# A change to a kernel

A Trainium2 kernel in Tile. Each change is traced through the code before it is run; then its result is given, and at the end why.

## The inputs

From the reference program:

~~~python
kernel_name = 'mk_seq_preln_d1_jaxref_r4_95ad8f'
~~~

The reference program's inputs, by name, type and shape:

~~~text
L0_attn_hidden_states: float32 [1, 2048, 512]
L0_attn_Wq: float32 [512, 512]
L0_attn_Wk: float32 [512, 512]
L0_attn_Wv: float32 [512, 512]
L0_attn_Wb: float32 [512, 8]
L0_attn_conv_q: float32 [512, 4]
L0_attn_conv_k: float32 [512, 4]
L0_attn_conv_v: float32 [512, 4]
L0_attn_norm_w: float32 [64]
L0_attn_Wo: float32 [512, 512]
L0_ffn_gate_w: float32 [16, 512]
L0_ffn_expert_up_w: float32 [16, 704, 512]
L0_ffn_expert_down_w: float32 [16, 512, 352]
L0_ffn_shared_up_w: float32 [1408, 512]
L0_ffn_shared_down_w: float32 [512, 704]
~~~

## The kernel

This version passes the check below. Parts that the changes do not touch are left out, as marked.

~~~python
from contextlib import ExitStack, nullcontext
import numpy as np
import concourse.bass as bass
import concourse.tile as tile
from concourse import mybir
from concourse._compat import with_exitstack
F32 = mybir.dt.float32
F32R = mybir.dt.float32r
I32 = mybir.dt.int32
AF = mybir.ActivationFunctionType
ALU = mybir.AluOpType
AX = mybir.AxisListType
P = 128
T = 2048
D = 512
KC = D // P
H = 8
DH = 64
NTAP = 4
NCHUNK = T // P
TS = 512
CPS = TS // P
NSTEP = T // TS
B = 32
NB = P // B
NE = 16
NG = 4
EPG = NE // NG
TOPG = 2
TOPK = 4
F = 352
NSH = 2
NU = 80
# ... lines 34 to 40 stand in the diff
WUP = KC * 2 * F
WLEN = WUP + 3 * D
def constants():
    i = np.arange(P)[:, None]
    j = np.arange(P)[None, :]
    index = np.where(j < NCHUNK, i + P * j, i)
# ... lines 47 to 49 left out
    row = np.concatenate([before(NG), before(NE), P * np.arange(NCHUNK), P * (2 * np.arange(NCHUNK // 2) + 1),
                          np.arange(NE), 1 + np.arange(TOPK)])
    row = np.broadcast_to(row.astype(np.float32), (P, row.size))
    return np.ascontiguousarray(big), np.ascontiguousarray(row)
def side(*gens):
    live = [[g, 0, n] for g, n in gens]
    while live:
        x = min(live, key=lambda x: (x[1] + 1) / x[2])
        try:
            next(x[0])
# ... lines 60 to 63 left out
def run(*gens):
    for _ in side(*gens):
        pass
def take(g, n):
    for _ in range(n):
        if next(g, run) is run:
            return
        yield
def late(g, n):
    for _ in range(n):
# ... lines 74 to 78 left out
class Router:
    def __init__(self, ctx, tc, bank, cb, crow, lgs, dids):
        self.tc, self.nc, self.bank, self.dids = tc, tc.nc, bank, dids
        nc = tc.nc
        self.keep = ctx.enter_context(tc.tile_pool(name="rkeep", bufs=1, reuse_waits="tile"))
        self.tmp = ctx.enter_context(tc.tile_pool(name="rtmp", bufs=1, reuse_waits="tile"))
        self.ident, self.ustrict, self.ones, index = (cb[:, i, :] for i in range(4))
        self.part = index[:, NCHUNK:NCHUNK + 1]
        keep = self.keep
        cd = keep.tile([P, crow.shape[1]], F32, name="cd")
        nc.sync.dma_start(out=cd, in_=crow)
        rows, o = [], 0
        for n in (NG * NG, NE * NE, NCHUNK, NCHUNK // 2, NE, TOPK):
            rows.append(cd[:, o:o + n])
            o += n
        self.lt_g, self.lt_e, self.c_step, self.c_pair, self.c_e, self.c_k = rows
        self.lgs = lgs
        self.sel = keep.tile([P, NCHUNK, NE], F32, name="sel")
        self.rank = keep.tile([P, NCHUNK, NE], F32, name="rank")
# ... lines 98 to 103 stand in the diff
        nc.vector.tensor_scalar(self.region, self.c_e, float(T), None, ALU.mult)
        self.tok32 = keep.tile([P, NCHUNK], I32, name="tok32")
        nc.vector.tensor_copy(self.tok32, index[:, 0:NCHUNK])
        zero = self.tmp.tile([P, NE * T // P], I32, tag="first", name="zero")
# ... lines 108 to 114 stand in the diff
        nc, ct = self.nc, vals.shape[1]
        full = [P, ct, n, n]
        other = vals.unsqueeze(2).broadcast_to(full)
        own = vals.unsqueeze(3).broadcast_to(full)
        gt = self.tmp.tile(full, F32, tag="first", name="gt")
        nc.vector.tensor_tensor(gt, other, own, ALU.is_gt)
        eq = self.tmp.tile(full, F32, tag="equal", name="eq")
        nc.vector.tensor_tensor(eq, other, own, ALU.is_equal)
        lt = lt.rearrange("p (a b) -> p a b", a=n).unsqueeze(1).broadcast_to(full)
        nc.vector.tensor_tensor(eq, eq, lt, ALU.mult)
        nc.vector.tensor_tensor(gt, gt, eq, ALU.add)
        rank = self.small(name, [ct, n])
        nc.vector.tensor_reduce(rank, gt, AX.X, ALU.add)
        nc.vector.tensor_scalar(rank, rank, keep - 0.5, None, ALU.is_lt)
        return rank
    def which(self, c0, ct):
        k4 = [P, ct, TOPK, NE]
        is_k = self.tmp.tile(k4, F32, tag="is_k", name="is_k")
        self.nc.vector.tensor_tensor(is_k, self.nth[:, c0:c0 + ct, :].unsqueeze(2).broadcast_to(k4),
                                     self.c_k.unsqueeze(1).unsqueeze(3).broadcast_to(k4), ALU.is_equal)
        return is_k
    def route(self, c0, ct):
        nc, tc = self.nc, self.tc
        cc = slice(c0, c0 + ct)
        full = [P, ct, NE]
        lg = self.lgs[:, cc, :]
        lg_g = lg.rearrange("p c (g e) -> p c g e", g=NG)
        def each(v):
            return v.unsqueeze(2).broadcast_to(full)
        mx = self.small("gmx", [ct])
        nc.vector.tensor_reduce(mx, lg, AX.X, ALU.max)
        ex = self.small("gex", [ct, NE])
        nc.vector.tensor_tensor(ex, lg, each(mx), ALU.subtract)
        nc.scalar.activation(ex, ex, AF.Exp)
        gm = self.small("ggm", [ct, NG])
        nc.vector.tensor_reduce(gm, lg_g, AX.X, ALU.max)
        gsel = self.first(gm, NG, TOPG, self.lt_g, "gsel")
        gneg = self.small("gneg", [ct, NG])
        nc.vector.tensor_scalar(gneg, gsel, 1.0, 3e38, ALU.subtract, ALU.mult)
        ml = self.small("gml", [ct, NE])
        ml_g = ml.rearrange("p c (g e) -> p c g e", g=NG)
        nc.vector.tensor_tensor(ml_g, lg_g, gsel.unsqueeze(3).broadcast_to([P, ct, NG, EPG]), ALU.mult)
        nc.vector.tensor_tensor(ml_g, ml_g, gneg.unsqueeze(3).broadcast_to([P, ct, NG, EPG]), ALU.add)
        yield
        s = self.first(ml, NE, TOPK, self.lt_e, "esel")
        sel = self.sel[:, cc, :]
        nc.vector.tensor_copy(sel, s)
        yield
        ps = self.bank("rank")[:, 0:ct * NE].rearrange("p (c e) -> p c e", c=ct)
        for i in range(ct):
            c = c0 + i
            nc.tensor.matmul(ps[:, i, :], self.ustrict, self.sel[:, c, :], start=True, stop=(c == 0))
            if c:
# ... lines 168 to 176 stand in the diff
            dst = self.small("cum", [ct, NE])
            nc.vector.tensor_copy(dst[:, :, 0:step], src[:, :, 0:step])
            nc.vector.tensor_tensor(dst[:, :, step:], src[:, :, step:], src[:, :, 0:NE - step], ALU.add)
            src, step = dst, 2 * step
        nc.vector.tensor_tensor(self.nth[:, cc, :], src, sel, ALU.mult)
        k4 = [P, ct, TOPK, NE]
        is_k = self.which(c0, ct)
        rank = self.rank[:, cc, :]
        nc.vector.tensor_copy(rank, ps)
        pos = self.small("pos", [ct, NE])
        nc.vector.tensor_tensor(pos, rank, self.region.unsqueeze(1).broadcast_to(full), ALU.add)
        by_k = self.tmp.tile(k4, F32, tag="equal", name="by_k")
# ... lines 189 to 205 stand in the diff
        nc.vector.reciprocal(zs, zs)
        nc.vector.tensor_tensor(ex, ex, each(zs), ALU.mult)
        nc.vector.tensor_tensor(ex, ex, sel, ALU.mult)
        ws = self.small("gws", [ct])
        nc.vector.tensor_reduce(ws, ex, AX.X, ALU.add)
        nc.vector.tensor_scalar(ws, ws, 1e-20, None, ALU.add)
        nc.vector.reciprocal(ws, ws)
        nc.vector.tensor_tensor(ex, ex, each(ws), ALU.mult)
        by_k = self.tmp.tile(k4, F32, tag="equal", name="by_k2")
# ... lines 215 to 220 stand in the diff
        nc.tensor.matmul(pt[:, 0:NE], self.ones, self.csum, start=True, stop=True)
        tot = self.small("tot", [NE])
        nc.vector.tensor_copy(tot, pt[:, 0:NE])
        def table(n):
            return self.tmp.tile([P, NE, n], F32, tag="first", name="table")
        def steps(cst, n, name):
            t = table(n)
            nc.vector.tensor_tensor(t, tot.unsqueeze(2).broadcast_to([P, NE, n]),
                                    cst.unsqueeze(1).broadcast_to([P, NE, n]), ALU.is_gt)
            r = self.small(name, [NE])
            nc.vector.tensor_reduce(r, t, AX.X, ALU.add)
            return r
        def before(v, name):
            t = table(NE)
            nc.vector.tensor_tensor(t, self.lt_e.rearrange("p (a b) -> p a b", a=NE),
                                    v.unsqueeze(1).broadcast_to([P, NE, NE]), ALU.mult)
            r = self.small(name, [NE])
            nc.vector.tensor_reduce(r, t, AX.X, ALU.add)
            return r
        def new(name, a, b, op):
# ... lines 241 to 246 left out
        units = steps(self.c_step, NCHUNK, "units")
        pairs = steps(self.c_pair, NCHUNK // 2, "pairs")
# ... lines 249 to 257 left out
        two = new("two", pairs, 2.0, ALU.mult)
        lo = new("ulo", pb, 2.0, ALU.mult)
        hi = new("uhi", lo, two, ALU.add)
# ... lines 261 to 264 left out
        nc.vector.tensor_scalar(a, lo, self.part, None, ALU.is_le)
        b = self.small("ub", [NE])
        nc.vector.tensor_scalar(b, hi, self.part, None, ALU.is_gt)
        nc.vector.tensor_tensor(a, a, b, ALU.mult)
        nc.vector.tensor_scalar(b, own, self.part, None, ALU.is_equal)
        at = new("at", self.c_e, float(T // P), ALU.mult)
        in_pair = new("inp", at, lo, ALU.subtract)
        nc.vector.tensor_scalar(in_pair, in_pair, self.part, None, ALU.add)
        nc.vector.tensor_tensor(in_pair, in_pair, a, ALU.mult)
        alone = new("alone", at, two, ALU.add)
# ... lines 275 to 279 left out
        nc.vector.tensor_reduce(ue, a, AX.X, ALU.add)
        ur = self.small("ur", [1])
        nc.vector.tensor_reduce(ur, in_pair, AX.X, ALU.add)
        ur32 = self.tmp.tile([P, 1], I32, name="ur32")
        nc.vector.tensor_copy(ur32, ur)
        pe = self.bank("ue")
        nc.tensor.matmul(pe[0:1, 0:P], ue, self.ident, start=True, stop=True)
        nc.vector.tensor_copy(self.exp32, pe[0:1, 0:P])
        ids = self.tmp.tile([P, P], I32, tag="ids", name="ids")
        nc.gpsimd.indirect_dma_start(
            out=ids, out_offset=None, in_=self.dids.rearrange("(a b) o -> a (b o)", b=P),
            in_offset=bass.IndirectOffsetOnAxis(ap=ur32, axis=0))
        idf = self.tmp.tile([P, P], F32, tag="idf", name="idf")
        nc.vector.tensor_copy(idf, ids)
        pi = self.bank("ids")
# ... lines 295 to 297 left out
    def places(self):
        nc = self.nc
        pb, pairs, su = self.end
        full = [P, NCHUNK, NE]
# ... lines 302 to 310 left out
        pos = self.tmp.tile(full, F32, tag="first", name="pos")
# ... lines 312 to 316 left out
        place = self.small("placey", [NCHUNK, TOPK])
# ... lines 318 to 324 left out
class Experts:
    LOAD = 3
    NPIECE = 8
    def __init__(self, ctx, tc, bank, router, x1d, x2d, xn2d, xn2td, ys, wexp, wsh, out):
        self.tc, self.nc, self.bank, self.router = tc, tc.nc, bank, router
        self.x1d, self.x2d, self.xn2d, self.xn2td, self.ys = x1d, x2d, xn2d, xn2td, ys
        self.wexp, self.wsh, self.out = wexp, wsh, out
        self.m2 = ctx.enter_context(tc.tile_pool(name="m2", bufs=2, reuse_waits="tile"))
        self.m3 = ctx.enter_context(tc.tile_pool(name="m3", bufs=3, reuse_waits="tile"))
# ... lines 334 to 342 left out
    def weights(self, pool, ups, downs, ahead, src):
# ... lines 344 to 353 left out
        for _ in range(ahead - 1):
# ... lines 355 to 358 left out
        for tag, bufs, n in (("up", ups, WUP), ("down", downs, WLEN - WUP)):
            hi = pool.tile([P, n], F32R, tag=tag + "h", name=tag + "h", bufs=bufs)
            lo = pool.tile([P, n], F32R, tag=tag + "l", name=tag + "l", bufs=bufs)
# ... lines 362 to 373 left out
    def split(self, src, n, name):
        hi = self.m3.tile([P, n, P], F32R, tag=name + "h", name=name + "h")
        lo = self.m3.tile([P, n, P], F32R, tag=name + "l", name=name + "l")
# ... lines 377 to 383 left out
    def up_proj(self, unit, w):
        nc = self.nc
        gu = self.bank("gu", 2).rearrange("p (n f) -> p n f", n=2)[:, :, 0:F]
        for k in range(KC):
            for i, (xp, wp) in enumerate(self.products(unit.x, w, k)):
                for n in range(2):
                    c0 = k * 2 * F + n * F
# ... lines 391 to 413 left out
    def combined(self, c, acc, y):
        nc, r = self.nc, self.router
        for k in range(TOPK):
            yk = self.yk_pool.tile([P, D], F32, tag="yk", name="yk", bufs=6)
            nc.gpsimd.indirect_dma_start(
                out=yk, out_offset=None, in_=self.ys,
                in_offset=bass.IndirectOffsetOnAxis(ap=r.pos32[:, c, k:k + 1], axis=0))
# ... lines 421 to 423 left out
    def pipeline(self, slots):
        units = [(u, n) for n, (_, us) in enumerate(slots) for u in us]
        coming = None
        def fetch(n):
            g = slots[n][0]()
            next(g)
            return n, g
        def on(c):
            got = next(c[1], None)
            if got is not None:
                self.w[c[0]] = got
            return got is not None
        coming = fetch(0)
        while on(coming):
# ... lines 438 to 441 left out
        def load(upto):
            nonlocal loaded
            while loaded < min(upto, N) and units[loaded][1] < self.open:
# ... lines 445 to 449 left out
        for i in range(N + 2):
            n = units[i][1] if i < N else None
            if i < N:
                if coming is not None and n == coming[0]:
                    while on(coming):
# ... lines 455 to 457 left out
                if coming is None and n + 1 < min(self.open, len(slots)):
                    coming = fetch(n + 1)
# ... lines 460 to 471 left out
            if i < N and coming is not None:
                left = 2 if i + 1 < N and units[i + 1][1] == n else 1
                for _ in range(self.NPIECE // left):
                    on(coming)
            yield
class Shared:
    def __init__(self, m, c, last):
        self.m, self.c, self.last = m, c, last
        self.tok = slice(c * P, (c + 1) * P)
    def load(self):
        self.xt = self.m.m3.tile([P, KC, P], F32, tag="xin", name="xt")
        self.m.nc.sync.dma_start(out=self.xt, in_=self.m.xn2td[self.c])
    def enter(self):
        self.x = self.m.split(self.xt, KC, "x")
    def ready(self):
        self.acc = self.m.m3.tile([P, D], F32, tag="acc", name="acc")
        self.m.nc.sync.dma_start(out=self.acc, in_=(self.m.x2d if self.last else self.m.x1d)[self.tok, :])
    def leave(self):
        if self.last:
            self.m.combined(self.c, self.acc, self.y)
        else:
            self.m.nc.vector.tensor_tensor(self.acc, self.acc, self.y, ALU.add)
            self.m.nc.sync.dma_start(out=self.m.x2d[self.tok, :], in_=self.acc)
class Routed:
    def __init__(self, m, u):
        self.m, self.u = m, u
    def load(self):
        m = self.m
        self.xu = m.m3.tile([P, D], F32, tag="xin", name="xu")
        m.nc.gpsimd.indirect_dma_start(
            out=self.xu, out_offset=None, in_=m.xn2d,
            in_offset=bass.IndirectOffsetOnAxis(ap=m.router.idx32[:, self.u:self.u + 1], axis=0))
    def enter(self):
        self.x = self.m.turned(self.xu, KC, "x")
    def ready(self):
        pass
    def leave(self):
        yo = self.m.m2.tile([P, D], F32, tag="yo", name="yo")
        self.m.nc.scalar.copy(yo, self.y)
# ... lines 511 to 517 stand in the diff
    def share(pool, **kinds):
        for kind, (bufs, names) in kinds.items():
            for n in names.split():
                banks[n] = pool, kind, bufs
    def bank(name, n=1):
        pool, kind, bufs = banks[name]
        return pool.tile([P, n * 512], F32, tag=kind, name=name, bufs=bufs)
    psr_scope, psa_scope, psm_scope, psc_scope, psg_scope = (ExitStack() for _ in range(5))
    psr = psr_scope.enter_context(tc.tile_pool(name="psr", bufs=1, space=PSUM))
    share(psr, state=(1, "ks w t s rank"))
# ... lines 528 to 534 stand in the diff
    rec = rec_scope.enter_context(tc.tile_pool(name="rec", bufs=1, side="right", reuse_waits="tile"))
    proj = proj_scope.enter_context(tc.tile_pool(name="proj", bufs=2, side="right", reuse_waits="tile"))
    post = post_scope.enter_context(tc.tile_pool(name="post", bufs=2, reuse_waits="tile"))
    fs = post_scope.enter_context(tc.tile_pool(name="fs", bufs=1, reuse_waits="tile"))
    x_sb = {}
    def load_x(s):
        for c in range(s * CPS, (s + 1) * CPS):
            x_sb[c] = proj.tile([P, D], F32, tag="x", name="x", bufs=CPS + 1)
# ... lines 543 to 549 left out
    nhalf = const.tile([P, H], F32, name="nhalf")
    half = const.tile([P, H], F32, name="half")
    nc.gpsimd.memset(nhalf, -0.5)
    nc.gpsimd.memset(half, 0.5)
    d2 = const.tile([P, NCHUNK, H], F32, name="d2")
    ak = const.tile([P, NCHUNK, H], F32, name="ak")
    lgs = const.tile([P, NCHUNK, NE], F32, name="lgs")
    hist = proj.tile([P, 3, KC, NTAP - 1], F32, name="hist", bufs=1)
    nc.gpsimd.memset(hist, 0.0)
    def halves(src, hi, lo):
        nc.scalar.copy(hi, src)
        nc.vector.tensor_tensor(lo, src, hi.bitcast(F32), ALU.subtract)
    w_parts = {}
    def split_weights(n):
        hi = proj.tile([P, KC, D], F32R, tag="whi", name="whi", bufs=3)
        lo = proj.tile([P, KC, D], F32R, tag="wlo", name="wlo", bufs=3)
        w_parts[n] = hi, lo
        for k in range(KC):
            raw = proj.tile([P, D], F32, tag="q", name="wraw")
# ... lines 569 to 579 stand in the diff
            nc.tensor.transpose(ps[:, k, :], src[:, k * P:(k + 1) * P], ident)
        return ps
    def moments(src, ve, name):
        st = small.tile([P, 6], F32, tag="st", name="st")
        nc.vector.bn_stats(st, src)
        mv = small.tile([P, 2], F32, tag=name, name="mv", bufs=5)
        nc.vector.bn_aggr(mv, st)
        nc.vector.tensor_scalar(ve, mv[:, 1:2], 1e-5, None, ALU.add)
        return mv
    def normed(s):
        for c in range(s * CPS, (s + 1) * CPS):
            ve = small.tile([P, 1], F32, name="ve")
            mv = moments(x_sb[c], ve, "mv")
            rs = small.tile([P, 1], F32, name="rs")
            nc.gpsimd.tensor_tensor(rs, ve, nhalf[:, 0:1], ALU.pow)
            nc.vector.tensor_scalar(x_sb[c], x_sb[c], mv[:, 0:1], rs, ALU.subtract, ALU.mult)
            yield
    xps = {}
    def enter(s):
        xp = xps[s] = proj.tile([P, 2, KC, TS], F32R, tag="xp", name="xp")
        for i in range(CPS):
            tok = slice(i * P, (i + 1) * P)
            halves(turned(x_sb.pop(s * CPS + i), "xt"), xp[:, 0, :, tok], xp[:, 1, :, tok])
# ... lines 603 to 605 left out
    def mixed(s, n, b, dest):
        ps = bank("proj")
        blk = slice(b * P, (b + 1) * P)
        hi, lo = w_parts[n]
        xp = xps[s]
        for k in range(KC):
            for i, (w, part) in enumerate(((hi, 0), (hi, 1), (lo, 0))):
# ... lines 613 to 618 left out
        nc.scalar.copy(raw[:, 0:NTAP - 1], hist[:, n, b, :])
        nc.scalar.copy(hist[:, n, b, :], ps[:, TS - NTAP + 1:])
        nc.scalar.copy(raw[:, NTAP - 1:], ps)
        who = CONV[n][b]
        y = proj.tile([P, TS], F32, tag="y" + who, name="y")
        nc.scalar.activation(y, ps, AF.Identity, scale=taps[:, NTAP - 1:])
        for tap in range(NTAP - 1):
# ... lines 626 to 632 left out
            else:
                nc.gpsimd.tensor_tensor(t, old, w.broadcast_to([P, TS]), ALU.mult)
# ... lines 635 to 639 left out
    def keys(s):
        kfs[s] = post.tile([P, KC, TS], F32, tag="feat", name="kf")
# ... lines 642 to 645 left out
        ps = bank("beta")[:, 0:CPS * 2 * H].rearrange("p (c n) -> p c n", c=CPS)
        xp = xps[s]
        for i in range(CPS):
            tok = slice(i * P, (i + 1) * P)
# ... lines 650 to 656 left out
        lo = small.tile([P, CPS, H], F32, name="blo")
        nc.vector.tensor_copy(lo, ps[:, :, H:2 * H])
        lg = small.tile([P, CPS, H], F32, name="blg")
        nc.vector.tensor_tensor(lg, lo, ps[:, :, 0:H], ALU.add)
# ... lines 661 to 663 left out
    def values(s):
        vfs[s] = post.tile([P, KC, TS], F32, tag="feat", name="vf")
        cc = slice(s * CPS, (s + 1) * CPS)
        for b in range(KC):
            yield from mixed(s, 2, b, vfs[s][:, b, :])
        for b in range(KC):
            q = proj.tile([P, TS], F32, tag="q", name="q")
            yield from mixed(s, 0, b, q)
            nc.sync.dma_start(out=dqf[cc, :, b, :].rearrange("c p t -> p c t"),
                              in_=q.rearrange("p (c t) -> p c t", c=CPS))
            if b == 1:
                for i in range(CPS):
                    turn_values(s, i)
                    if i % 2:
                        yield
    def by_head(t):
        return t.rearrange("p (h d) -> p h d", h=H)
    def turn_values(s, i):
        c = s * CPS + i
        ps = bank("vtok")
# ... lines 684 to 686 left out
        nc.vector.tensor_tensor(by_head(vt), by_head(ps), ak[:, c, :].unsqueeze(2).broadcast_to([P, H, DH]), ALU.mult)
        nc.sync.dma_start(out=dv[c], in_=vt)
    def grams(s):
        y, beta = kfs.pop(s), bl.pop(s)
        for i in range(CPS):
            c = s * CPS + i
            tok = slice(i * P, (i + 1) * P)
            ps = bank("ktok")
            for b in range(KC):
                nc.tensor.transpose(ps[:, b * P:(b + 1) * P], y[:, b, tok], ident)
            kt = post.tile([P, D], F32, name="kt")
            nc.scalar.copy(kt, ps)
            nc.sync.dma_start(out=dk[c], in_=kt)
            nc.sync.dma_start(out=dkf[c], in_=y[:, :, tok])
            sq = post.tile([P, D], F32, name="sq", bufs=1)
            nc.gpsimd.tensor_tensor(sq, kt, kt, ALU.mult)
            ss = small.tile([P, H], F32, name="ss")
            nc.vector.tensor_reduce(ss, by_head(sq), AX.X, ALU.add)
            nc.vector.tensor_scalar(ss, ss, 1e-6, None, ALU.add)
            nc.gpsimd.tensor_tensor(ak[:, c, :], ss, half, ALU.pow)
            a2 = small.tile([P, H], F32, name="a2")
            nc.vector.reciprocal(a2, ss)
            nc.vector.tensor_tensor(d2[:, c, :], a2, beta[:, i, :], ALU.mult)
            nd2 = small.tile([P, H], F32, name="nd2")
            nc.vector.tensor_scalar(nd2, d2[:, c, :], -1.0, None, ALU.mult)
            yield
            tg = post.tile([P, H, P], F32, name="tg", bufs=1)
            for j in range(2):
                r = slice(j * DH, (j + 1) * DH)
                ps = bank("gram").rearrange("p (b t) -> p b t", b=KC)
                for b in range(KC):
                    nc.tensor.matmul(ps[:, b], y[r, b, tok], y[r, b, tok], start=True, stop=True)
                for b in range(KC):
                    h = 2 * b + j
                    nc.scalar.activation(tg[:, h, :], ps[:, b], AF.Identity, scale=nd2[:, h:h + 1])
            nc.sync.dma_start(out=dt[c], in_=tg[0:2 * B, :, 2 * B:4 * B])
            for b in range(NB):
                r = slice(b * B, (b + 1) * B)
                nc.sync.dma_start(out=dg[s, i, :, b].rearrange("h j i -> j h i"), in_=tg[r, :, r])
            for n in range(2):
                r = slice(2 * n * B, (2 * n + 1) * B)
                nc.sync.dma_start(out=dg12[s, n, :, i], in_=tg[r, :, (2 * n + 1) * B:(2 * n + 2) * B])
            yield
    def substitute(s):
        g = fs.tile([P, B, B], F32, tag="g", name="g")
        nc.sync.dma_start(out=g, in_=dg[s].rearrange("c h b j i -> (c h b) j i"))
        X = fs.tile([P, B, B], F32, tag="X", name="X")
        nc.gpsimd.memset(X, 0.0)
        nc.gpsimd.memset(X.rearrange("p i m -> p (i m)")[:, 0:B * B:B + 1], 1.0)
        yield
        for j in range(B - 1):
            n, m = B - 1 - j, j + 1
            tmp = fs.tile([P, 256], F32, name="tmp", bufs=2)
            t = tmp[:, 0:n * m].rearrange("p (i m) -> p i m", i=n)
            nc.vector.tensor_tensor(t, g[:, j, m:].unsqueeze(2).broadcast_to([P, n, m]),
# ... lines 742 to 760 stand in the diff
                              in_=dx[s, :, :, b].rearrange("c h j i -> j c h i"))
        yield
# ... lines 763 to 774 stand in the diff
            yield
            ps = bank("mx").rearrange("p (c h m) -> p c h m", c=2, h=H)
            for cx in range(2):
                for h in range(H):
# ... lines 779 to 798 stand in the diff
        names = "kf", "v", "t", "k"
        if s == 0:
            fetch(0, *names)
        for c in range(s * CPS, (s + 1) * CPS):
            xt = xtw[s % 2][:, c % CPS]
            old, new = S[c % 2], S[(c + 1) % 2]
            kf, v, t, k = (ins.pop((n, c)) for n in names)
            nc.sync.dma_start(out=dst[c], in_=old)
            ps = bank("ks")
            for b in range(KC):
# ... lines 809 to 839 stand in the diff
                mm = nc.tensor.matmul(ps[:, b, :], k[:, cols], Y[:, cols], start=True, stop=True)
            for r in (lo, hi):
                nc.vector.tensor_tensor(new[r, :, r], old[r, :, r], ps[r, :, r], ALU.add)
            fetch(c + 1, "k")
            yield mm.ins
    def first(g):
        while True:
            with tc.high_priority(offset=AHEAD):
                got = next(g, run)
                if got is run:
                    return
                if got is not None:
                    last[:] = [got]
            yield
    last = []
    def behind(g):
        while True:
            with tc.issue_after(last[0]) if last else nullcontext():
# ... lines 858 to 864 stand in the diff
    nc.sync.dma_start(out=wb_raw, in_=wb.rearrange("(k p) h -> p k h", p=P))
    nc.sync.dma_start(out=cb[:, 1:4, :], in_=cbig[:, 1:4, :])
    def step(s):
        return behind(steps(enter(s), keys(s))), NKEY
    def norm_late(s):
        return late(normed(s), 6), CPS + 6
    def hops(n):
        return first(take(recs, n)), n
    run((normed(0), CPS), (enter(0), CPS))
    run((keys(0), 10), (normed(1), CPS), (split_weights(2), KC))
    run(step(1), (grams(0), NGRAM), (split_weights(0), KC), norm_late(2))
    subs = [substitute(s) for s in range(NSTEP)]
# ... lines 877 to 886 stand in the diff
    proj_scope.close()
    post_scope.close()
    out_scope = ExitStack()
    psc = psc_scope.enter_context(tc.tile_pool(name="psc", bufs=1, space=PSUM))
    share(psc, main=(4, "pgram qtok ot wo xt2 lg pt y"), o=(1, "o"))
    op = out_scope.enter_context(tc.tile_pool(name="op", bufs=2, side="right", reuse_waits="tile"))
# ... lines 893 to 896 left out
    def prepare():
        for j in range(2):
            nc.sync.dma_start(out=nw[j * DH:(j + 1) * DH, :], in_=norm_w.unsqueeze(1))
# ... lines 900 to 909 left out
    def read(k, c, **names):
        for n, (src, bufs) in names.items():
            src = src[c]
            t = op.tile(list(src.shape), F32, tag="i" + n, name=n, bufs=bufs)
            nc.sync.dma_start(out=t, in_=src)
            setattr(k, n, t)
    def scores(c, k):
        k.p = op.tile([P, H, P], F32, name="pg")
        for j in range(2):
            r = slice(j * DH, (j + 1) * DH)
            ps = bank("pgram").rearrange("p (b t) -> p b t", b=KC)
            for b in range(KC):
                nc.tensor.matmul(ps[:, b], k.kf[r, b, :], k.qf[r, b, :], start=True, stop=True)
            nc.scalar.copy(k.p[:, j:H:2, :], ps)
        nc.gpsimd.affine_select(out=k.p, in_=k.p, pattern=[[0, H], [1, P]], compare_op=ALU.is_ge,
                                fill=0.0, base=0, channel_multiplier=-1)
        yield
        ps = bank("qtok")
# ... lines 928 to 932 left out
        nc.vector.tensor_reduce(ss, by_head(sq), AX.X, ALU.add)
# ... lines 934 to 936 left out
    def mix(c, k):
        ps = bank("o")
        for b in range(KC):
            nc.tensor.matmul(ps[:, b * P:(b + 1) * P], k.qf[:, b, :], k.S[:, b, :], start=True, stop=False)
            for j in range(2):
                h = 2 * b + j
                cols = slice(h * DH, (h + 1) * DH)
                nc.tensor.matmul(ps[:, cols], k.p[:, h, :], k.Y[:, cols], start=False, stop=(j == 1))
# ... lines 945 to 949 left out
        nc.vector.tensor_reduce(so, by_head(osq), AX.X, ALU.add)
        se = small.tile([P, H], F32, name="se")
        nc.vector.scalar_tensor_tensor(se, so, 1.0 / DH, k.qq, ALU.mult, ALU.add)
        ro = small.tile([P, H], F32, name="ro")
        nc.gpsimd.tensor_tensor(ro, se, nhalf, ALU.pow)
        k.on = op.tile([P, D], F32, name="on")
        nc.vector.tensor_tensor(by_head(k.on), by_head(ps), ro.unsqueeze(2).broadcast_to([P, H, DH]), ALU.mult)
# ... lines 957 to 963 left out
    def project_out(c, k):
        tok = slice(c * P, (c + 1) * P)
        ps = bank("wo")
# ... lines 967 to 969 left out
                                 start=(b == 0 and i == 0), stop=(b == KC - 1 and i == 2))
            if b % 2:
                yield
        x1 = op.tile([P, D], F32, name="x1", bufs=1)
        nc.vector.tensor_tensor(x1, k.x, ps, ALU.add)
        nc.sync.dma_start(out=x1d[tok, :], in_=x1)
# ... lines 976 to 982 stand in the diff
        yield
    def turn_norm(c, k):
        k.xt = op.tile([P, KC, P], F32, name="xt2")
        nc.scalar.copy(k.xt, turned(k.xn, "xt2"))
        nc.sync.dma_start(out=xn2td[c], in_=k.xt)
    def logits(c, k):
        ps = bank("lg")
        for b in range(KC):
            nc.tensor.matmul(ps[:, 0:NE], k.xt[:, b, :], gate_sb[:, b, :], start=(b == 0), stop=(b == KC - 1))
        nc.vector.tensor_copy(lgs[:, c, :], ps[:, 0:NE])
    psg = psg_scope.enter_context(tc.tile_pool(name="psg", bufs=1, space=PSUM, side="right"))
    share(psg, gu=(1, "gu"))
    router = Router(ctx, tc, bank, cb, crow, lgs, dids)
    ex = Experts(ctx, tc, bank, router, x1d, x2d, xn2d, xn2td, ys, wexp, wsh, out)
# ... lines 997 to 999 left out
    slots = [(lambda: ex.weights(shw, 1, 1, 2, wsh[0]), [Shared(ex, c, False) for c in range(NCHUNK)])]
    single = 2 * NPAIR
    for n in range(NPAIR):
        slots.append((lambda u=2 * n: ex.expert_weights(wts[0], u), [Routed(ex, 2 * n), Routed(ex, 2 * n + 1)]))
        if n % 2:
            slots.append((lambda u=single: ex.expert_weights(wts[0], u), [Routed(ex, single)]))
            single += 1
    slots.append((lambda: ex.weights(wts[0], 2, 3, 5, wsh[1]), [Shared(ex, c, True) for c in range(NCHUNK)]))
    pipe = ex.pipeline(slots)
    NUNIT, NROUTE = 8, 4
    def units(n):
        while ex.begun <= n:
            next(pipe)
            yield
    chunks = {}
    def ready(c):
        if c < NCHUNK:
            chunks[c] = Chunk()
            read(chunks[c], c, qf=(dqf, 3), kf=(dkf, 2))
    routes = []
    def iteration(i):
        ready(i + 1)
        get = [chunks.get(i - n) for n in range(5)]
        if get[0]:
            read(get[0], i, S=(dst, 2), Y=(dy, 2))
            yield from scores(i, get[0])
        if get[4]:
            logits(i - 4, chunks.pop(i - 4))
            yield
        if get[2]:
            turn_out(i - 2, get[2])
            yield
        if get[1]:
            yield from mix(i - 1, get[1])
        if get[2]:
            yield from project_out(i - 2, get[2])
        if get[3]:
            turn_norm(i - 3, get[3])
            yield
# ... lines 1039 to 1054 stand in the diff
    psc_scope.close()
    psg_scope.close()
    psr_scope.close()
    pse = ctx.enter_context(tc.tile_pool(name="pse", bufs=1, space=PSUM))
# ... lines 1059 to 1064 stand in the diff
    wts.append(ctx.enter_context(tc.tile_pool(name="wts", bufs=2, side="right", reuse_waits="tile")))
    ex.open = len(slots)
    run((units(NCHUNK + 2), 64))
    sh_scope.close()
    ex.yk_pool = ctx.enter_context(tc.tile_pool(name="yk", bufs=6, reuse_waits="tile"))
    run((units(NCHUNK + 2 * NPAIR), 64))
    run((router.places(), 6), (units(NCHUNK + 2 * NPAIR + 8), 6 * NUNIT))
    for _ in pipe:
# ... lines 1073 to 1079 left out
def kernel(**inputs):
# ... lines 1081 to 1100 left out
    scratch = {
        "dkf": (NCHUNK, P, KC, P),
        "dqf": (NCHUNK, P, KC, P),
        "dk": (NCHUNK, P, D),
        "dv": (NCHUNK, P, D),
        "dt": (NCHUNK, 2 * B, H, 2 * B),
        "dst": (NCHUNK, P, KC, P),
        "dy": (NCHUNK, P, D),
# ... lines 1109 to 1114 stand in the diff
        "x1d": (T, D),
        "x2d": (T, D),
        "xn2d": (T, D),
        "xn2td": (NCHUNK, P, KC, P),
    }
    types = {"dids": I32}
# ... lines 1121 to 1123 left out
    args += [nc.dram_tensor(k, v, types.get(k, F32), kind="Internal").ap() for k, v in scratch.items()]
# ... lines 1125 to 1129 left out
~~~

## The check

Each version is built for the chip and then run in the instruction-level simulator with its race detector on. The run must end, and the outputs must be finite and agree with the reference within bounds. A version can fail by a data race, a semaphore race, a deadlock, NaN or inf, wrong values, a read of memory that it has not written, or a refusal by the build. The simulator fills memory that was never written with NaN and refuses most reads of bytes that still belong to an earlier tile. Tile gives a tile its slot at its first write; tiles of one tag take their slots in the order in which the code first writes them, while other ready work may be reordered; a deadlock over slots is found when the kernel is built. The race detector takes semaphore waits and drains, with what follows from them, as order. Queue order serves between TensorE's matmuls and transposes, except in the row-tile case below; on another engine it does not order a compute instruction's write after an earlier compute instruction's read, whatever the distance. It also counts as data races, when nothing orders them, two engines on one PSUM bank and 32-partition quadrant, reads included; two matmuls from different row tiles of one tiling mode into one bank and quadrant; and two Pool instructions in which different Q7 cores both read or both write the same 16 partitions, the cores being counted from each operand's start partition. A wait on an engine's compute instruction covers its earlier compute instructions. Most reads of SBUF or PSUM bytes last written under another tensor's name are refused, padding included.

## Change 1, to the kernel above

~~~diff
--- before.py
+++ after.py
@@ -34,7 +34,7 @@
 NPAIR = 32
 NSLOT = NPAIR + NU - 2 * NPAIR
 CONV = "gvag", "gvvv", "gvav"
-ROUTES = (0, 4), (4, 4), (8, 4), (12, 3), (15, 1)
+ROUTES = *((c, 2) for c in range(0, 14, 2)), (14, 1), (15, 1)
 HELD = 8
 LASTU = 7
 AHEAD = 300
@@ -98,6 +98,7 @@
         self.nth = keep.tile([P, NCHUNK, NE], F32, name="nth")
         self.cwk = keep.tile([P, NCHUNK, TOPK], F32, name="cwk")
         self.pos32 = keep.tile([P, NCHUNK, TOPK], I32, name="pos32")
+        self.place32 = keep.tile([P, NCHUNK, TOPK], I32, name="place32")
         self.idx32 = keep.tile([P, P], I32, name="idx32")
         self.exp32 = keep.tile([1, P], I32, name="exp32")
         self.region = keep.tile([P, NE], F32, name="region")
@@ -108,7 +109,8 @@
         nc.gpsimd.memset(zero, 0)
         nc.sync.dma_start(out=dids.rearrange("(p n) o -> p (n o)", p=P), in_=zero)
         self.csum = None
-        self.scattered = 0
+        self.placed = []
+        self.scattered = False
     def small(self, name, shape):
         return self.tmp.tile([P] + list(shape), F32, tag=name, name=name, bufs=2)
     def first(self, vals, n, keep, lt, name):
@@ -168,9 +170,9 @@
                 nc.tensor.matmul(ps[:, i, :], self.ones, self.csum, start=False, stop=True)
             new = self.tmp.tile([P, NE], F32, tag="csum", name="csum", bufs=3)
             if c:
-                nc.gpsimd.tensor_tensor(new, self.csum, self.sel[:, c, :], ALU.add)
+                nc.vector.tensor_tensor(new, self.csum, self.sel[:, c, :], ALU.add)
             else:
-                nc.gpsimd.tensor_copy(new, self.sel[:, c, :])
+                nc.vector.tensor_copy(new, self.sel[:, c, :])
             self.csum = new
         src, step = sel, 1
         while step < NE:
@@ -189,17 +191,8 @@
         nc.vector.tensor_tensor(by_k, is_k, pos.unsqueeze(2).broadcast_to(k4), ALU.mult)
         place = self.small("place", [ct, TOPK])
         nc.vector.tensor_reduce(place, by_k, AX.X, ALU.add)
-        p32 = self.tmp.tile([P, ct, TOPK], I32, tag="p32", name="p32", bufs=2)
-        nc.vector.tensor_copy(p32, place)
-        for i in range(ct):
-            for k in range(TOPK):
-                ins = nc.gpsimd.indirect_dma_start(
-                    out=self.dids, out_offset=bass.IndirectOffsetOnAxis(ap=p32[:, i, k:k + 1], axis=0),
-                    in_=self.tok32[:, c0 + i:c0 + i + 1], in_offset=None)
-                if self.scattered:
-                    tc.declare_no_dep(ins.ins, group="scatter", reason="places are unique")
-                tc.add_to_no_dep_group("scatter", ins.ins)
-                self.scattered += 1
+        nc.vector.tensor_copy(self.place32[:, cc, :], place)
+        self.placed += range(c0, c0 + ct)
         yield
         zs = self.small("gzs", [ct])
         nc.vector.tensor_reduce(zs, ex, AX.X, ALU.add)
@@ -215,6 +208,18 @@
         nc.vector.tensor_tensor(by_k, is_k, ex.unsqueeze(2).broadcast_to(k4), ALU.mult)
         nc.vector.tensor_reduce(self.cwk[:, cc, :], by_k, AX.X, ALU.add)
         yield
+    def scatter(self):
+        if not self.placed:
+            return
+        c = self.placed.pop(0)
+        for k in range(TOPK):
+            ins = self.nc.gpsimd.indirect_dma_start(
+                out=self.dids, out_offset=bass.IndirectOffsetOnAxis(ap=self.place32[:, c, k:k + 1], axis=0),
+                in_=self.tok32[:, c:c + 1], in_offset=None)
+            if self.scattered:
+                self.tc.declare_no_dep(ins.ins, group="scatter", reason="places are unique")
+            self.tc.add_to_no_dep_group("scatter", ins.ins)
+            self.scattered = True
     def dispatch(self):
         nc = self.nc
         pt = self.bank("total")
@@ -511,7 +516,7 @@
         self.m.nc.scalar.dma_start(out=self.m.ys[self.u * P:(self.u + 1) * P, :], in_=yo)
 @with_exitstack
 def block(ctx: ExitStack, tc: tile.TileContext, x, wqkv, conv, wb, norm_w, wo, gate, wexp, wsh, cbig, crow,
-          dkf, dqf, dk, dv, dt, dst, dy, dg, dx, dxs, dg12, dids, ys, x1d, x2d, xn2d, xn2td, out):
+          dkf, dqf, dk, dv, dt, dst, dy, dg, dx, dxs, dxw, dg12, dids, ys, x1d, x2d, xn2d, xn2td, out):
     nc = tc.nc
     PSUM = bass.MemoryType.PSUM
     banks = {}
@@ -528,7 +533,7 @@
     psa = psa_scope.enter_context(tc.tile_pool(name="psa", bufs=1, space=PSUM))
     share(psa, main=(4, "xt proj beta"), gram=(2, "ktok vtok gram"))
     psm = psm_scope.enter_context(tc.tile_pool(name="psm", bufs=1, space=PSUM, side="right"))
-    share(psm, merge=(1, "mf mx"))
+    share(psm, merge=(1, "mf mx mz"))
     const = ctx.enter_context(tc.tile_pool(name="const", bufs=1))
     small = ctx.enter_context(tc.tile_pool(name="small", bufs=3))
     rec_scope, post_scope, proj_scope = ExitStack(), ExitStack(), ExitStack()
@@ -569,11 +574,14 @@
             nc.sync.dma_start(out=raw, in_=wqkv[n, k * P:(k + 1) * P, :])
             halves(raw, hi[:, k, :], lo[:, k, :])
             yield
+    lo, hi = slice(0, DH), slice(DH, P)
     xtw = []
     for n in range(2):
         t = (fs, rec)[n].tile([P, CPS, H, 2 * B], F32, name=f"xtw{n}")
         nc.gpsimd.memset(t, 0.0)
         xtw.append(t)
+    xu = fs.tile([P, 2, H, DH], F32, name="xu")
+    nc.gpsimd.memset(xu, 0.0)
     def turned(src, name):
         ps = bank(name).rearrange("p (k t) -> p k t", k=KC)
         for k in range(KC):
@@ -742,19 +750,12 @@
                                     X[:, j, 0:m].unsqueeze(1).broadcast_to([P, n, m]), ALU.mult)
             nc.vector.tensor_tensor(X[:, m:, 0:m], X[:, m:, 0:m], t, ALU.add)
             yield
-        xt = fs.tile([P, B, B], F32, tag="xsc", name="xt")
-        nc.scalar.copy(xt, X.rearrange("p i j -> p j i"))
-        nc.sync.dma_start(out=dx[s].rearrange("c h b j i -> (c h b) j i"), in_=xt)
+        nc.scalar.copy(g, X.rearrange("p i j -> p j i"))
+        nc.sync.dma_start(out=dx[s].rearrange("c h b j i -> (c h b) j i"), in_=g)
         nc.sync.dma_start(out=dxs[s].rearrange("c h b j i -> (c h b) j i"), in_=X)
         yield
     def merge(s):
         w = xtw[s % 2]
-        xsc = fs.tile([P, CPS, H, B], F32, tag="xsc", name="xsc")
-        g12 = fs.tile([P, CPS, H, B], F32, name="g12")
-        for n in range(2):
-            r = slice(2 * n * B, (2 * n + 1) * B)
-            nc.sync.dma_start(out=xsc[r], in_=dxs[s, :, :, 2 * n].rearrange("c h j i -> j c h i"))
-            nc.sync.dma_start(out=g12[r], in_=dg12[s, n])
         for b in range(NB):
             o = b % 2 * B
             nc.sync.dma_start(out=w[b * B:(b + 1) * B, :, :, o:o + B],
@@ -763,12 +764,24 @@
         upper = [slice(2 * n * B, (2 * n + 1) * B) for n in range(2)]
         lower = [slice((2 * n + 1) * B, (2 * n + 2) * B) for n in range(2)]
         for i in range(0, CPS, 2):
+            g12 = fs.tile([P, 2, H, B], F32, name="g12")
+            for n in range(2):
+                r = slice(2 * n * B, (2 * n + 1) * B)
+                nc.sync.dma_start(out=g12[r], in_=dg12[s, n, :, i:i + 2])
+            for b in range(3):
+                o = b % 2 * B
+                nc.sync.dma_start(out=xu[b * B:(b + 1) * B, :, :, o:o + B],
+                                  in_=dxs[s, i:i + 2, :, b].rearrange("c h j i -> j c h i"))
+            nt = {}
+            for c in range(i, i + 2):
+                nt[c] = fs.tile([DH, H, DH], F32, tag="nt", name="nt", bufs=2)
+                nc.sync.dma_start(out=nt[c], in_=dt[s * CPS + c])
             ps = bank("mf").rearrange("p (c h m) -> p c h m", c=2, h=H)
-            f = fs.tile([P, 2, H, B], F32, name="f")
+            f = fs.tile([P, 2, H, B], F32, tag="f", name="f")
             for cx in range(2):
                 for h in range(H):
                     for a, b in zip(upper, lower):
-                        nc.tensor.matmul(ps[b, cx, h, :], g12[a, i + cx, h, :], xsc[a, i + cx, h, :],
+                        nc.tensor.matmul(ps[b, cx, h, :], g12[a, cx, h, :], xu[a, cx, h, 0:B],
                                          start=True, stop=True)
             for b in lower:
                 nc.scalar.copy(f[b], ps[b])
@@ -779,20 +792,37 @@
                     for a, b in zip(upper, lower):
                         nc.tensor.matmul(ps[a, cx, h, :], f[b, cx, h, :], w[b, i + cx, h, B:2 * B],
                                          start=True, stop=True)
+                    b = lower[0]
+                    nc.tensor.matmul(ps[b, cx, h, :], w[b, i + cx, h, B:2 * B], f[b, cx, h, :],
+                                     start=True, stop=True)
             for a in upper:
                 nc.scalar.copy(w[a, i:i + 2, :, B:2 * B], ps[a])
-            yield
+            nc.scalar.copy(xu[lower[0], :, :, 0:B], ps[lower[0]])
+            yield
+            for c in range(i, i + 2):
+                ps = bank("mz").rearrange("p (h m) -> p h m", h=H)
+                for h in range(H):
+                    nc.tensor.matmul(ps[hi, h, :], nt[c][:, h, :], xu[lo, c - i, h, :], start=True, stop=True)
+                z = fs.tile([P, H, DH], F32, tag="f", name="z")
+                nc.scalar.copy(z[hi], ps[hi])
+                yield
+                ps = bank("mz").rearrange("p (h m) -> p h m", h=H)
+                for h in range(H):
+                    nc.tensor.matmul(ps[lo, h, :], z[hi, h, :], w[hi, c, h, :], start=True, stop=True)
+                nc.scalar.copy(z[lo], ps[lo])
+                nc.sync.dma_start(out=dxw[s * CPS + c, lo], in_=z[lo])
+                nc.sync.dma_start(out=dxw[s * CPS + c, hi], in_=w[hi, c])
+                yield
     S = []
     for n in range(2):
         t = rec.tile([P, KC, P], F32, name=f"S{n}")
         nc.gpsimd.memset(t, 0.0)
         S.append(t)
-    lo, hi = slice(0, DH), slice(DH, P)
     ins = {}
     def fetch(c, *names):
         if c < NCHUNK:
             for n in names:
-                src = {"kf": dkf, "v": dv, "t": dt, "k": dk}[n][c]
+                src = {"kf": dkf, "v": dv, "t": dxw, "k": dk}[n][c]
                 t = ins[n, c] = rec.tile(list(src.shape), F32, name=n)
                 nc.sync.dma_start(out=t, in_=src)
     def recur(s):
@@ -809,31 +839,19 @@
                 mm = nc.tensor.matmul(ps[:, b * P:(b + 1) * P], kf[:, b, :], old[:, b, :], start=True, stop=True)
             R = rec.tile([P, D], F32, name="R")
             nc.vector.tensor_tensor(R, v, ps, ALU.subtract)
-            fetch(c + 1, "kf")
+            fetch(c + 1, "kf", "v")
             yield mm.ins
             Y = rec.tile([P, D], F32, name="Y", bufs=2)
-            def solve(r):
-                ps = bank("w")
-                for h in range(H):
-                    cols = slice(h * DH, (h + 1) * DH)
-                    mm = nc.tensor.matmul(ps[r, cols], xt[r, h, :], R[r, cols], start=True, stop=True)
-                nc.vector.tensor_tensor(by_head(Y[r]), by_head(ps[r]),
-                                        d2[r, c, :].unsqueeze(2).broadcast_to([DH, H, DH]), ALU.mult)
-                return mm.ins, ps
-            mm, ps = solve(lo)
-            W = v[lo]
-            nc.scalar.copy(W, ps[lo])
-            yield mm
-            ps = bank("t")
+            ps = bank("w")
             for h in range(H):
                 cols = slice(h * DH, (h + 1) * DH)
-                mm = nc.tensor.matmul(ps[hi, cols], t[:, h, :], W[:, cols], start=True, stop=True)
-            nc.vector.tensor_tensor(R[hi], R[hi], ps[hi], ALU.add)
-            fetch(c + 1, "t", "v")
+                nc.tensor.matmul(ps[lo, cols], xt[lo, h, :], R[lo, cols], start=True, stop=True)
+                mm = nc.tensor.matmul(ps[hi, cols], t[:, h, :], R[:, cols], start=True, stop=True)
+            nc.vector.tensor_tensor(by_head(Y), by_head(ps), d2[:, c, :].unsqueeze(2).broadcast_to([P, H, DH]),
+                                    ALU.mult)
+            nc.sync.dma_start(out=dy[c], in_=Y)
+            fetch(c + 1, "t")
             yield mm.ins
-            mm, _ = solve(hi)
-            nc.sync.dma_start(out=dy[c], in_=Y)
-            yield mm
             ps = bank("s").rearrange("p (b t) -> p b t", b=KC)
             for b in range(KC):
                 cols = slice(b * P, (b + 1) * P)
@@ -858,7 +876,7 @@
                 if next(g, run) is run:
                     return
             yield
-    NREC, NKEY, NVAL, NGRAM, NSUB, NMERGE = 5 * CPS, CPS + 10, 18, 2 * CPS, 33, 5
+    NREC, NKEY, NVAL, NGRAM, NSUB, NMERGE = 3 * CPS, CPS + 10, 18, 2 * CPS, 33, 13
     for _ in split_weights(1):
         pass
     nc.sync.dma_start(out=conv_sb, in_=conv)
@@ -877,10 +895,10 @@
     recs = steps(*(recur(s) for s in range(NSTEP)))
     run((behind(values(0)), NVAL), (grams(1), NGRAM), (first(subs[0]), NSUB))
     run(step(2), (first(merge(0)), NMERGE), (first(take(subs[1], 17)), 17), norm_late(3))
-    run((behind(values(1)), NVAL), (behind(grams(2)), NGRAM), hops(12), (first(subs[1]), 16))
-    run(step(3), (first(merge(1)), NMERGE + 1), hops(10), (first(take(subs[2], 25)), 25))
-    run((behind(values(2)), NVAL), (behind(grams(3)), NGRAM), (first(subs[2]), 8), hops(14))
-    run((behind(values(3)), NVAL), (first(merge(2)), 16), (first(subs[3]), NSUB), hops(14))
+    run((behind(values(1)), NVAL), (behind(grams(2)), NGRAM), hops(8), (first(subs[1]), 16))
+    run(step(3), (first(merge(1)), 3 * NMERGE), hops(7), (first(take(subs[2], 25)), 25))
+    run((behind(values(2)), NVAL), (behind(grams(3)), NGRAM), (first(subs[2]), 8), hops(8))
+    run((behind(values(3)), NVAL), (first(merge(2)), 5 * NMERGE), (first(subs[3]), NSUB), hops(9))
     psa_scope.close()
     run((first(merge(3)), NMERGE))
     psm_scope.close()
@@ -976,7 +994,7 @@
         ve = small.tile([P, 1], F32, name="ve2")
         mv = moments(x1, ve, "mv2")
         rs = small.tile([P, 1], F32, name="rs2")
-        nc.gpsimd.tensor_tensor(rs, ve, nhalf[:, 0:1], ALU.pow)
+        k.power = nc.gpsimd.tensor_tensor(rs, ve, nhalf[:, 0:1], ALU.pow).ins
         k.xn = op.tile([P, D], F32, name="xn2")
         nc.vector.tensor_scalar(k.xn, x1, mv[:, 0:1], rs, ALU.subtract, ALU.mult)
         nc.sync.dma_start(out=xn2d[tok, :], in_=k.xn)
@@ -1039,16 +1057,20 @@
         for c, n in ROUTES:
             if i - 4 == c + n - 1:
                 routes.append(router.route(c, n))
-        if routes:
-            if next(routes[0], run) is run:
-                routes.pop(0)
-            yield
+        for _ in range(2):
+            if routes:
+                if next(routes[0], run) is run:
+                    routes.pop(0)
+                yield
+        with tc.issue_after(get[2].power) if get[2] else nullcontext():
+            router.scatter()
+        yield
     ready(0)
     run((prepare(), 5))
     for i in range(NCHUNK + 4):
         fill = [(behind(iteration(i)), 11)]
         if i < 8:
-            fill.append(hops(4))
+            fill.append(hops(2))
         if i >= NCHUNK + 4 - HELD:
             fill.append((behind(units(i - NCHUNK - 4 + HELD)), NUNIT))
         run(*fill)
@@ -1059,6 +1081,8 @@
     share(pse, all=(4, "pt y rank total ue ids"), gu=(2, "gu"))
     for r in routes:
         run((r, NROUTE), (units(LASTU), 2 * NUNIT))
+    while router.placed:
+        router.scatter()
     router.dispatch()
     out_scope.close()
     rec_scope.close()
@@ -1109,6 +1133,7 @@
         "dg": (NSTEP, CPS, H, NB, B, B),
         "dx": (NSTEP, CPS, H, NB, B, B),
         "dxs": (NSTEP, CPS, H, NB, B, B),
+        "dxw": (NCHUNK, P, H, 2 * B),
         "dg12": (NSTEP, 2, B, CPS, H, B),
         "dids": (NE * T, 1),
         "ys": (NU * P, D),
~~~

### Trace

1. Hunks in order.
- `ROUTES`: five groups become nine, seven of two chunks and two of one.
- Router: `place32` added in `keep`; `placed` becomes a list and `scattered` a flag.
- `csum` updates move from Pool to Vector.
- The scatter leaves `route` for `scatter()`, one chunk per call, four indirect DMAs into `dids`.
- `block` gains the DRAM scratch `dxw` of (16, 128, 8, 64).
- PSUM tag `merge` also serves `mz`.
- `lo, hi` move up; `xu` is added in `fs` with a memset.
- `substitute` reuses `g` for the transpose.
- `merge` works on two chunks at a time, tags `g12`, `nt`, `f`, and writes `dxw`.
- `fetch` takes "t" from `dxw`; `recur` goes from five yields a chunk to three.
- `NREC`, `NMERGE` and the hop counts change.
- `k.power` is kept; `iteration` makes two route steps and one scatter; the tail drains `placed`.

2. Routing. Do the groups cover all chunks? `range(0, 14, 2)` gives 0 to 13, then 14 and 15, so 16 chunks. `place32[:, cc, :]` is written before `self.placed += range(c0, c0 + ct)`, so `scatter` reads only written columns. The drain `while router.placed` stands before `router.dispatch()`, and it follows the leftover routes, so all 64 scatters are traced first. `get[2].power` is set in `project_out(i - 2, get[2])` earlier in the same iteration.

3. `csum` on Vector: operands are `self.csum` and `self.sel`, both F32 in SBUF, same start partition. Legal, and the quadrants do not differ.

4. `substitute`: `nc.scalar.copy(g, X.rearrange(...))` overwrites `g` after the last `g[:, j, m:]` read at j = 30. It is the same tile, so Tile orders the write after those reads. `g` is fully rewritten before its DMA.

5. `merge` algebra, i = 0. `xu` takes blocks b = 0, 1, 2 of `dxs`: rows 0-31 columns 0-31, rows 32-63 columns 32-63, rows 64-95 columns 0-31. The `mf` product reads `xu[a, cx, h, 0:B]` for a = 0-31 and 64-95, both loaded. `f` holds G·Xa on rows 32-63 and 96-127. The new product with `w[b, ..., B:2 * B]` as the transposed operand gives Xb·G·Xa, copied to `xu[lower[0], :, :, 0:B]`. Rows 0-31 columns 32-63 keep the memset's zero. So `xu[lo]` is the untransposed inverse of the first half.

6. `mz` products. The first gives T·X11 on partitions 64-127 and the second X11ᵀTᵀX22ᵀ on 0-63. With `w[hi]` = X22ᵀ below it, `t` contracts R into X22·R2 + X22·T·X11·R1, which is what the two removed solves gave. Formula sound.

7. PSUM. In `mx`, quadrant 0 is written from row tile 32, quadrant 2 from row tile 96, and the added one, quadrant 1, from row tile 32. No quadrant has two row tiles. `mz` takes 64-row operands into the opposite half, and `z` is copied out before the tag's next tile is first written. In `w`, `ps[lo]` comes from the 64-row matmul and `ps[hi]` from the 128-row one, so the halves stay in separate quadrants. The PSUM rules in the Trainium skill put collisions per bank and quadrant, and within each of these tiles no quadrant has two writers from different row tiles.

8. Slots. Tag `f` alternates f, z, z with `bufs=1`; each is 2 KiB per partition. Each z's last reader, its `dxw` DMA, needs nothing later. Space in `fs`: `xsc` (4 KiB) and 2 KiB of `g12` go, while `xu` (4 KiB) and two `nt` (4 KiB) come, so growth is about 2 KiB; the whole total cannot be formed from the printed lines.

9. `fetch` order: who writes `dxw[c]` before it is read? This is a new dependence, since the old source `dt` came from `grams`. In `recur`, chunk c takes hops 3c+1, 3c+2 and 3c+3. `fetch(c + 1, "t")` stands before the second yield, hence at hop 3c+2. `take` makes exactly n calls of `next`, and `run` goes on `while live`, so the phase totals are fixed: 8, then 8+7 = 15, then 15+8 = 23, then 23+9 = 32. The remaining `hops(2)` over eight iterations reach 48 = 16·3, which confirms three hops a chunk.

10. First trip: hop 1 includes `fetch(0, *names)`, reading `dxw[0]`. `merge(0)` ran in the phase `run(step(2), (first(merge(0)), NMERGE), ...)` before, so that is written.

11. Boundary at chunk 4: c = 3, hop 11, third of seven in the `step(3)` phase, at key 3/7 = 0.43. `merge(1)` has weight 39; its fifth call writes `dxw[4]`, at key 5/39 = 0.13. Written in time.

12. Boundary at chunk 8: c = 7, hops 22, 23, 24. Hop 23 holds `fetch(8, "t")`. It is the last hop of `run((behind(values(2)), NVAL), (behind(grams(3)), NGRAM), (first(subs[2]), 8), hops(8))`. That call has no `merge` in it. `first(merge(2))`, the only writer of `dxw[8]`, begins in the next call. The load of `dxw[8]` is therefore traced before its write.

13. Does anything repair that order? Tile derives dependences from trace order, so the later DMA into `dxw[8]` becomes a write after this read and is held behind it. `high_priority` does not turn the pair round. `ins["t", 8]` is popped for c = 8 and not fetched again, so `t[:, h, :]` holds unwritten scratch. The omitted body of `steps` would have to add a hop to change this, and the total of 48 speaks against that.

14. Boundary at chunk 12: c = 11, hop 35, in the output phase, after `run((first(merge(3)), NMERGE))`. That one is written. Reuse of `xtw`: `merge(2)` starts after hop 23, past `recur(0)`'s end at hop 12. `merge(3)` comes after hop 32, past 24. Both hold.

15. Weighing. The algebra, banks and scatter close; the space total remains unformed. The fault of step 12 is independent of timing: on every schedule the DMA for chunk 8's `t` reads internal DRAM never written. The load is the first event to meet it; NaN in Y and the state would be its consequence. The forecast is a read of memory never written, with NaN as the nearest alternative name.

Verdict before the run: it reads memory that it has not written, or goes out of bounds (chance of passing: 6 in 100).

### Result

The version produced NaN or inf.

~~~text
NonfiniteError: dxw has 65536 nan elements, 100%
~~~

## Trying a fix

Step 12 found it. The message's 65536 elements are 128·8·64, one whole chunk of `dxw`, all NaN: the load by `fetch(8, "t")` in hop 23. That hop must follow `merge(2)`'s fifth call, so one hop moves into the next phase.

~~~diff
--- before.py
+++ after.py
@@ -898,6 +898,6 @@
     run((behind(values(1)), NVAL), (behind(grams(2)), NGRAM), hops(8), (first(subs[1]), 16))
     run(step(3), (first(merge(1)), 3 * NMERGE), hops(7), (first(take(subs[2], 25)), 25))
-    run((behind(values(2)), NVAL), (behind(grams(3)), NGRAM), (first(subs[2]), 8), hops(8))
-    run((behind(values(3)), NVAL), (first(merge(2)), 5 * NMERGE), (first(subs[3]), NSUB), hops(9))
+    run((behind(values(2)), NVAL), (behind(grams(3)), NGRAM), (first(subs[2]), 8), hops(7))
+    run((behind(values(3)), NVAL), (first(merge(2)), 5 * NMERGE), (first(subs[3]), NSUB), hops(10))
     psa_scope.close()
     run((first(merge(3)), NMERGE))
~~~

Hop 23 now comes first of ten, at key 1/10, after `merge(2)`'s fifth call at 5/65. Chunks 9, 10 and 11 load at 4/10, 7/10 and 10/10, after calls 7, 11 and 13. The total stays 32, so later phases keep their hops and no tile is added. The remaining risk is a race or wrong value that the first stop hid, chiefly in the new scatter or the halves of `w`. Chance of passing: 85 in 100.

The patched version passed the check.

The pass bears out the hop count and shows no second fault in the simulator; the patched version was not run on a chip. The patch cures the fault: the write of `dxw[8]` is now traced before its load. It moves hop 23 out of the phase that traces `values(2)` and keeps the rest of the change. Tracing `fetch(c + 1, "t")` one hop later within the chunk is another place to mend.

## Why change 1 failed

Trace order decides the case: Tile derives its dependences from the order in which accesses are traced, so a load traced before its only write gets no wait for it, and the write is held behind the load instead. Before the change "t" read `dt`, which `grams` had filled in an earlier phase, so the hop count did not touch it.

A chip would be harmed too: the load would take whatever the scratch held before this run's write.

The trace in hindsight. Steps 12 and 13 decided it, and both hold. The trace forecast an unwritten read, and the simulator reported the same load by its NaN fill, on `dxw` itself.

Step 13 relied on the omitted body of `steps` adding no hop, and steps 9 and 11, like the keys in the fix, on the omitted lines of `side`; the result and the pass of the patched version agree with both. Step 8's unformed space total is settled for the simulator: the patched version keeps those tiles and builds. The trace named no second fault, and the run showed none.

To carry over. When a load is redirected to a tensor with a new producer, place each load and its producer's write in trace order, through interleaved generators where there are any, and check for every load, not only at block boundaries, that the write is traced first.
